# A change to a kernel

A Trainium2 kernel in raw Bass. Each change is traced through the code before it is run; then its result is given, and at the end why.

## The inputs

From the reference program:

~~~python
kernel_name = 'mk_vit_tower_d2_tok_img768_r4_accd10'
~~~

The reference program's inputs, by name, type and shape:

~~~text
x: float32 [4, 3, 224, 224]
L0_tok_conv_w: float32 [192, 3, 4, 4]
L0_tok_conv_b: float32 [192]
L0_tok_k_w: float32 [96, 192]
L0_tok_k_b: float32 [96]
L0_tok_v_w: float32 [96, 192]
L0_tok_v_b: float32 [96]
L0_tok_q_w: float32 [96, 192]
L0_tok_q_b: float32 [96]
L0_tok_proj_w: float32 [192, 96]
L0_tok_proj_b: float32 [192]
L0_attn_Wq: float32 [192, 64]
L0_attn_Wk: float32 [192, 64]
L0_attn_Wv: float32 [192, 192]
L0_attn_Wf: float32 [192, 64]
L0_attn_bf: float32 [64]
L0_attn_Wo: float32 [192, 192]
L0_attn_gamma: float32 [192]
L0_attn_beta: float32 [192]
L0_ffn_w1: float32 [192, 96]
L0_ffn_b1: float32 [96]
L0_ffn_w2: float32 [96, 8]
L0_ffn_b2: float32 [8]
L0_ffn_down_w: float32 [8, 192, 256]
L0_ffn_down_b: float32 [8, 256]
L0_ffn_up_w: float32 [8, 256, 192]
L0_ffn_gamma: float32 [192]
L0_ffn_beta: float32 [192]
L1_attn_w_qkv: float32 [576, 192]
L1_attn_w_proj: float32 [192, 192]
L1_attn_b_proj: float32 [192]
L1_ffn_w_in: float32 [1024, 192]
L1_ffn_g_in: float32 [192]
L1_ffn_w_out: float32 [192, 512]
L1_ffn_g_out: float32 [512]
~~~

## The kernel

This version passes the check below. Parts that the changes do not touch are left out, as marked.

~~~python
from contextlib import ExitStack
import concourse.bass as bass
from concourse import mybir
F32 = mybir.dt.float32
F32R = mybir.dt.float32r
BF16 = mybir.dt.bfloat16
U32 = mybir.dt.uint32
I32 = mybir.dt.int32
ACT = mybir.ActivationFunctionType
ALU = mybir.AluOpType
AX = mybir.AxisListType
B = 4
TOK = 3136
# ... lines 14 to 21 left out
NC = B * CPI
# ... lines 23 to 54 left out
def mixer_phase(nc, ins, h, bns, eye, held):
    with ExitStack() as ctx:
# ... lines 57 to 67 left out
        xq = sb("xq", [X1, TOK])
# ... lines 69 to 122 left out
        def _(sp):
# ... lines 124 to 130 left out
            sp.dma_start(xq[:, 0:CH], ins["xT"][0][:, 0:CH]).then_inc(xq_first, 16)
            for b in range(B):
# ... lines 133 to 144 left out
                sp.dma_start(xq[:, first:TOK], ins["xT"][b][:, first:TOK]).then_inc(xq_in, 16)
        @block.gpsimd
        def _(pool):
# ... lines 148 to 153 left out
            def split(b):
# ... lines 155 to 159 left out
                nc.gpsimd.tensor_tensor(xl[b % 2][:], x32[:], xh[b % 2][:].bitcast(F32),
                                        ALU.subtract).then_inc(x_split, 1)
# ... lines 162 to 197 left out
        def _(pe):
# ... lines 199 to 210 left out
            def make_y(g, b, c):
                pe.matmul(pmisc[0:XS, 0:CH], A2[:], xq[:, bass.ds(c * CH, CH)],
# ... lines 213 to 340 left out
        def _(dve):
# ... lines 342 to 375 left out
            def shift_y(g, first=False):
# ... lines 377 to 384 left out
                nc.vector.tensor_tensor(yl[:], ysum[:], yh[:].bitcast(F32), ALU.subtract).then_inc(y_shifted, 1)
# ... lines 386 to 416 left out
            nc.vector.tensor_tensor(xl[0][:], x32[:], xh[0][:].bitcast(F32), ALU.subtract).then_inc(x_split, 1)
# ... lines 418 to 436 left out
def finish_stats(nc, name, bns, mean, rstd, vtok, eps, held=(), own=None):
    with ExitStack() as ctx:
# ... lines 439 to 457 left out
        def _(dve):
            nc.vector.tensor_tensor(mean[:], bns[:, :, 1], bns[:, :, 4], ALU.add).then_inc(done, 1)
            nc.vector.tensor_tensor(dif[:], bns[:, :, 1], bns[:, :, 4], ALU.subtract).then_inc(done, 1)
# ... lines 461 to 478 left out
def attend_route_phase(nc, ins, h, bns, mean, rstd, minus, eye, held, gate, slot, shift, tile_e, tile_r, down,
# ... lines 480 to 484 left out
    with ExitStack() as ctx:
# ... lines 486 to 527 left out
        before = sb("before_in3", [T, T])
# ... lines 529 to 533 left out
        xr = [sb(f"xr3_{i}", [T, TPC, 256]) for i in range(G3)]
# ... lines 535 to 542 left out
        which = sb("which3", [T, TPC, E], U32)
# ... lines 544 to 569 left out
        names = ("w_in", "w_ready", "brow_mm", "minus_out", "xn_ready", "xtr_mm", "xn_half", "xH_out", "xL_out", "wx_in", "wx_high", "wx_low", "qk_mm", "ff_mm", "v_mm",
# ... lines 571 to 573 left out
        S = {n: sem(f"{n}_2") for n in names}
# ... lines 575 to 607 left out
        def _(pool):
# ... lines 609 to 631 left out
            def scatter(r, tiles):
                if 0 in tiles:
                    pool.wait_ge(R["idx_out"], r + 1)
                for q in tiles:
                    for k in range(2):
                        nc.gpsimd.indirect_dma_start(
                            rows_in, bass.IndirectOffsetOnAxis(ap=idx[r % G3][:, 2 * q + k:2 * q + k + 1], axis=0),
                            xr[r % G3][:, q, :], None).then_inc(scattered[r % G3], 16)
# ... lines 640 to 657 left out
        def _(pe):
# ... lines 659 to 668 left out
            def transpose_x(g):
# ... lines 670 to 676 left out
                mm.then_inc(S["xtr_mm"], 1)
# ... lines 678 to 748 left out
            def transpose_r(r):
# ... lines 750 to 753 left out
                for q in range(TPC):
                    for c in range(2):
                        mm = pe.transpose(ptr[0:KC, c, q * T:(q + 1) * T], xr[r % G3][:, q, c * KC:(c + 1) * KC],
# ... lines 757 to 819 left out
        def _(act):
            nc.scalar.preload_act_table_set("natural_log_exp_and_others")
            act.wait_ge(S["minus_out"], 1)
            def normalise(g, tiles):
                if 0 in tiles and g >= 2:
                    act.wait_ge(S["xtr_mm"], g - 1)
                for q in tiles:
                    t = g * TPC + q
                    ac = nc.scalar.activation(xn[g % 2][:, q, 0:D], h[:, t, :], ACT.Identity, bias=minus[:, t:t + 1],
# ... lines 829 to 833 left out
            def normalise_route(r, tiles):
# ... lines 835 to 838 left out
                x = xr[r % G3]
                for q in tiles:
                    t = r * TPC + q
                    ac = nc.scalar.activation(x[:, q, 0:D], h[:, t, :], ACT.Identity, bias=minus[:, t:t + 1],
# ... lines 843 to 850 left out
            def take_hidden(r):
                nc.scalar.preload_act_table(ACT.Gelu)
                act.wait_ge(R["r1_mm"], r + 1)
                nc.scalar.activation(r1[0:KC], prt, ACT.Gelu, bias=b1[:]).then_inc(R["r1_out"], 1)
# ... lines 855 to 861 left out
            def gate(g):
# ... lines 863 to 865 left out
                nc.scalar.activation(gates[:], gates[:], ACT.Ln, bias=1.0).then_inc(S["gate_out"], 1)
# ... lines 867 to 881 left out
            def high_x(g):
                act.wait_ge(S["xtr_mm"], g + 1)
# ... lines 884 to 942 left out
        def _(dve):
# ... lines 944 to 960 left out
            def low_x(g):
                dve.wait_ge(S["xH_out"], g + 1)
                nc.vector.tensor_tensor(xl[:], ptr[:, 0, 0:CH], xh[:, 0, :].bitcast(F32), ALU.subtract)
                nc.vector.tensor_tensor(xh[64:128, 1, :], ptr[64:128, 1, 0:CH], xh[64:128, 1, :].bitcast(F32),
                                        ALU.subtract).then_inc(S["xL_out"], 1)
# ... lines 966 to 994 left out
            def scan(g):
                dve.wait_ge(S["gate_out"], 2 * g + 2)
                nc.vector.tensor_tensor_scan(cum[:], ones[:], gates[:], 0.0 if g % CPI == 0 else tail[:],
                                             ALU.mult, ALU.subtract).then_inc(S["dvec"], 1)
# ... lines 999 to 1046 left out
            def softmax_head(r):
# ... lines 1048 to 1051 left out
                nc.vector.tensor_tensor(lg[:], logit, peak[:].broadcast_to([T, TPC, E]),
                                        ALU.subtract).then_inc(R["lg_out"], 1)
# ... lines 1054 to 1083 left out
            def split_low(half):
# ... lines 1085 to 1087 left out
                nc.vector.tensor_tensor(lo, lo.bitcast(F32), down[rows, :, half, :].bitcast(F32),
                                        ALU.subtract).then_inc(R["split"], 1)
            def map_tiles():
                nc.vector.tensor_copy(fill[:], run[0:1]).then_inc(R["map_out"], 1)
                nc.vector.tensor_tensor(count[:], run[:], region[:], ALU.subtract)
# ... lines 1093 to 1104 left out
                link(nc.vector.tensor_tensor(gone_t[:], steps[0:1], gone_t[:], ALU.subtract))
# ... lines 1106 to 1108 left out
                nc.vector.tensor_scalar(shift[:, 1:E], need[:, 0:E - 1], float(CH), float(REGION), ALU.mult,
                                        ALU.subtract)
            dve.wait_ge(S["wx_high"], 1)
            nc.vector.tensor_tensor(wxl[:, 0], wx[:, 0], wxh[:, 0].bitcast(F32), ALU.subtract)
            nc.vector.tensor_tensor(wxl[64:128, 1], wxh[64:128, 1].bitcast(F32), wxh[64:128, 1].bitcast(F32), ALU.subtract)
            nc.vector.tensor_tensor(wxl[0:64, 1], wx[0:64, 1], wxh[0:64, 1].bitcast(F32),
                                    ALU.subtract).then_inc(S["wx_low"], 1)
# ... lines 1116 to 1189 left out
def tile_phase(nc, ins, eye, down, slot, place, shift, tile_e, tile_r, rows_in, rows_out, held):
    with ExitStack() as ctx:
# ... lines 1192 to 1207 left out
        py = [ps(f"py3_{i}", [T, 2, 512]) for i in range(2)]
        names = ("w_in", "xtr_mm", "xT_out", "xL_out", "down_mm", "z_out", "zl_out", "up_mm", "y_out", "dvec", "high", "split")
        S = {n: sem(f"{n}_3b") for n in names}
# ... lines 1211 to 1226 left out
        def _(sp):
# ... lines 1228 to 1231 left out
            def load(t, i):
                src = rows(rows_in, t)
                if after(t, 2):
                    sp.wait_ge(S["w_in"], 16)
                    sp.wait_ge(S["xtr_mm"], t - 1)
# ... lines 1237 to 1261 left out
        def _(pe):
            def expert(t):
                return pe.value_load(tile_e[0:1, bass.ds(t, 1)], min_val=0, max_val=E - 1)
            def front(t, i, n):
# ... lines 1266 to 1271 left out
                mm.then_inc(S["xtr_mm"], 1)
# ... lines 1273 to 1310 left out
        def _(act):
            nc.scalar.preload_act_table(ACT.Gelu)
            act.wait_ge(S["w_in"], 16)
            def take_x(t, i):
                act.wait_ge(S["xtr_mm"], t + 1)
# ... lines 1316 to 1318 left out
            def gelu(t, i):
                e = act.value_load(tile_e[0:1, bass.ds(t, 1)], min_val=0, max_val=E - 1)
                for m in range(2):
                    bias = downb[:, bass.ds(2 * e + m, 1)]
# ... lines 1323 to 1326 left out
                    nc.scalar.activation(z[m][:], pz[m][:, 0:CH], ACT.Gelu, bias=bias)
                    nc.scalar.activation(zh[i][m][:], pz[m][:, 0:CH], ACT.Gelu, bias=bias).then_inc(S["z_out"], 1)
# ... lines 1329 to 1350 left out
        def _(pool):
            def tile(t, i, n, last=False, enter=True):
                for m in range(2):
# ... lines 1354 to 1356 left out
                    nc.gpsimd.tensor_tensor(zl[i][m][:], z[m][:], zh[i][m][:].bitcast(F32),
                                            ALU.subtract).then_inc(S["zl_out"], 1)
            tiles(pool, tile)
        @block.vector
        def _(dve):
            def take_low(t, i):
                dve.wait_ge(S["xT_out"], t + 1)
                nc.vector.tensor_tensor(xtl[i][:], ptr[:, 0, 0:CH], xth[i][:, 0, :].bitcast(F32), ALU.subtract)
                nc.vector.tensor_tensor(xth[i][64:128, 1, :], ptr[64:128, 1, 0:CH], xth[i][64:128, 1, :].bitcast(F32),
                                        ALU.subtract).then_inc(S["xL_out"], 1)
# ... lines 1367 to 1394 left out
            def split_low(half):
                dve.wait_ge(S["high"], half + 1)
                lo = upl[:, half * E:(half + 1) * E, :]
                nc.vector.tensor_tensor(lo, lo.bitcast(F32), uph[:, half * E:(half + 1) * E, :].bitcast(F32),
                                        ALU.subtract).then_inc(S["split"], 1)
# ... lines 1400 to 1404 left out
def linear_attention_phase(nc, ins, h, bns, rstd, minus, eye, gate, place, rows_out):
# ... lines 1406 to 1410 left out
    with ExitStack() as ctx:
# ... lines 1412 to 1455 left out
        names = ("e_in", "w_in", "w_ready", "xa_out", "half_out", "acc_out", "stat_out", "agg_out", "veps_out",
                 "rst_out", "off_out", "nrm_out", "dvec3", "hm_out", "stat4_out", "agg4_out", "veps4_out", "rst4_out",
                 "off4_out", "xn_ready", "xtr_mm", "xH_out", "xL_out", "xT_out", "qk_mm", "b_sum", "a_sum",
                 "g_mm", "g_out", "gt_mm", "gt_out", "t2_mm", "t2_out", "kv_mm", "kv_out", "m1_mm", "m1_out",
                 "wi_mm", "wi_out", "o_mm", "h_out", "dvec", "split")
        S = {n: sem(f"{n}_4") for n in names}
# ... lines 1462 to 1513 left out
        def _(pe):
            pe.wait_ge(S["w_in"], 16 * NW)
            pe.wait_ge(S["w_ready"], 4)
            def transposes(g):
# ... lines 1518 to 1525 left out
                mm.then_inc(S["xtr_mm"], 1)
# ... lines 1527 to 1632 left out
        def _(act):
            nc.scalar.preload_act_table(ACT.Abs)
            def rows_entered(g):
                for q in range(TPC):
                    t = g * TPC + q
                    ac = nc.scalar.activation(acc[g % 3][:, q, :], h[:, t, :], ACT.Identity, bias=minus[:, t:t + 1],
                                              scale=rstd[:, t:t + 1])
                ac.then_inc(S["xa_out"], 1)
            def rows_normed(g):
# ... lines 1642 to 1644 left out
                for q in range(TPC):
                    ac = nc.scalar.activation(yf[:, q, :], acc[g % 3][:, q, :], ACT.Identity, bias=off[:, q:q + 1],
                                              scale=rst[:, q:q + 1])
                ac.then_inc(S["nrm_out"], 1)
            def normalise(g):
# ... lines 1650 to 1652 left out
                for cols, src in ((slice(0, D), slice(0, D)), (slice(D, 256), slice(128, D))):
                    for q in range(TPC):
                        t = g * TPC + q
                        ac = nc.scalar.activation(xn[g % 2][:, q, cols], h[:, t, src], ACT.Identity,
                                                  bias=off4[:, q:q + 1], scale=rst4[:, q:q + 1])
                ac.then_inc(S["xn_ready"], 1)
            def high(g):
                act.wait_ge(S["xtr_mm"], g + 1)
# ... lines 1661 to 1695 left out
        def _(dve):
# ... lines 1697 to 1741 left out
            def low(g):
                dve.wait_ge(S["xH_out"], g + 1)
                nc.vector.tensor_tensor(xl[:], ptr[:, 0, 0:CH], xh[:, 0, :].bitcast(F32), ALU.subtract)
                nc.vector.tensor_tensor(xh[64:128, 1, :], ptr[64:128, 1, 0:CH], xh[64:128, 1, :].bitcast(F32),
                                        ALU.subtract).then_inc(S["xL_out"], 1)
# ... lines 1747 to 1798 left out
            def split_weights():
# ... lines 1800 to 1803 left out
                for dst, src in ((slice(0, D), slice(0, D)), (slice(D, 256), slice(D + 128, 2 * D)),
                                 (slice(256, 2 * D), slice(D, D + 128))):
                    nc.vector.tensor_tensor(wl[:, 0, dst], wT[:, 0, src], wh[:, 0, dst].bitcast(F32), ALU.subtract)
                    tt = nc.vector.tensor_tensor(wl[0:64, 1, dst], wT[0:64, 1, src], wh[0:64, 1, dst].bitcast(F32),
                                                 ALU.subtract)
# ... lines 1809 to 1852 left out
def bit_ffn_phase(nc, ins, h, bns, mean, rstd, var, eye, out):
    HID = 512
    MAGIC = 12582912.0
    with ExitStack() as ctx:
# ... lines 1857 to 1872 left out
        xg = sb("xg5", [T, TPC, D])
        xr = sb("xr5", [T, TPC, D])
        xq = sb("xq5", [T, TPC, D], BF16)
# ... lines 1876 to 1898 left out
        names = ("w_in", "w_ready", "wc", "wsum_mm", "xq_out", "xtr_mm", "xT_out", "in_mm", "up_mm", "sg_out", "y_out", "yg_out",
                 "ssq_out", "r2_in", "r2_out", "gin_in", "yq_out", "ytr_mm", "yT_out", "o_mm", "o_out", "stored", "dvec",
                 "dvec2", "xg_out", "am_out", "fac_in", "fac_out", "poolc", "d2_out", "xr_out", "yr_out", "s2_out", "ya_out")
        S = {n: sem(f"{n}_5") for n in names}
# ... lines 1903 to 1937 left out
        def _(pe):
# ... lines 1939 to 1944 left out
            def transpose_in(g):
                if g:
                    pe.wait_ge(S["xT_out"], g)
                pe.wait_ge(S["xq_out"], g + 1)
                for q in range(TPC):
                    for c in range(2):
                        mm = pe.transpose(pxt[:, c, q * T:(q + 1) * T], xq[:, q, c * KC:(c + 1) * KC], eyeb[0:T, 0:T])
                mm.then_inc(S["xtr_mm"], 1)
            def into(g, q):
                if g * TPC + q >= 2:
                    pe.wait_ge(S["y_out"], g * TPC + q - 1)
                for dst, o, done in ((pga, HID, "in_mm"), (pup, 0, "up_mm")):
                    for c in range(2):
                        mm = pe.matmul(dst[q % 2][0:T], xT[:, c, q * T:(q + 1) * T], winq[:, c, o:o + HID],
                                       start=(c == 0), stop=(c == 1))
                    mm.then_inc(S[done], 1)
            def transpose_y(g):
                pe.wait_ge(S["yq_out"], 2 * g + 2)
                for half in range(2):
                    for k in range(2):
                        for q in range(TPC):
                            mm = pe.transpose(pyt[:, half, k * CH + q * T:k * CH + (q + 1) * T],
                                              yq[:, q, (2 * half + k) * 128:(2 * half + k + 1) * 128], eyeb[0:T, 0:T])
                    mm.then_inc(S["ytr_mm"], 1)
            def enter(g):
                pe.wait_ge(S["xT_out"], g + 1)
                into(g, 0)
                into(g, 1)
            def outof(g, pair):
                if 2 * g + pair:
                    pe.wait_ge(S["o_out"], 2 * g + pair)
                pe.wait_ge(S["yT_out"], 2 * g + 2)
                for i in range(2):
                    q = 2 * pair + i
                    for k in range(4):
                        mm = pe.matmul(po[:, i * D:(i + 1) * D], yT[:, k, q * T:(q + 1) * T], woutq[:, k, :],
                                       start=(k == 0), stop=(k == 3), skip_group_check=True)
                mm.then_inc(S["o_mm"], 1)
            transpose_in(0)
            enter(0)
            for g in range(NC):
                if g:
                    transpose_y(g - 1)
                if g + 1 < NC:
                    transpose_in(g + 1)
                into(g, 2)
                into(g, 3)
                if g:
                    outof(g - 1, 0)
                    outof(g - 1, 1)
                if g + 1 < NC:
                    enter(g + 1)
            transpose_y(NC - 1)
            outof(NC - 1, 0)
            outof(NC - 1, 1)
        @block.scalar
        def _(act):
            act.wait_ge(S["fac_in"], 1)
            nc.scalar.activation(root[:], tmp[:], ACT.Sqrt).then_inc(S["fac_out"], 1)
            nc.scalar.preload_act_table(ACT.Silu)
            act.wait_ge(S["w_ready"], 2 + 3)
            def take_x(g):
                act.wait_ge(S["xtr_mm"], g + 1)
                nc.scalar.copy(xT[:, :, :], pxt[:, :, :]).then_inc(S["xT_out"], 1)
            def silu(g, q):
                act.wait_ge(S["in_mm"], g * TPC + q + 1)
                nc.scalar.activation(sg[q % 2][:], pga[q % 2][0:T], ACT.Silu, scale=dx[g % 2][:, q:q + 1]).then_inc(
                    S["sg_out"], 1)
            def squares(g, q):
                if g * TPC + q:
                    act.wait_ge(S["ssq_out"], g * TPC + q)
                if q == 0 and g:
                    act.wait_ge(S["r2_in"], g)
                act.wait_ge(S["y_out"], g * TPC + q + 1)
                nc.scalar.activation(junk[:], y[:, q, :], ACT.Square, accum_out=ssq[:, q:q + 1]).then_inc(
                    S["ssq_out"], 1)
            def scaled_y(g):
                act.wait_ge(S["s2_out"], g + 1)
                for q in (0, 1):
                    ac = nc.scalar.activation(yr[:, q, :], yg[:, q, :], ACT.Copy, bias=MAGIC, scale=s2[:, q:q + 1])
                ac.then_inc(S["ya_out"], 1)
            def whole_y(g, pair):
# ... lines 2027 to 2037 stand in the diff
            for g in range(NC):
                if g:
# ... lines 2040 to 2045 stand in the diff
                squares(g, 1)
                silu(g, 3)
                squares(g, 2)
                squares(g, 3)
                if g + 1 < NC:
                    take_x(g + 1)
                    silu(g + 1, 0)
                    silu(g + 1, 1)
            scaled_y(NC - 1)
            whole_y(NC - 1, 1)
            whole_y(NC - 1, 0)
            take_y(NC - 1)
        @block.vector
        def _(dve):
            def weigh_in(g):
                for q in range(TPC):
                    t = g * TPC + q
                    ins_ = nc.vector.scalar_tensor_tensor(xg[:, q, :], h[:, t, :], mean[:, t:t + 1], gin[:],
                                                          ALU.subtract, ALU.mult)
                ins_.then_inc(S["xg_out"], 1)
            def largest_in(g):
                dve.wait_ge(S["xg_out"], g + 1)
                nc.vector.tensor_reduce(am[:], xg[:], AX.X, ALU.max, apply_absolute_value=True).then_inc(S["am_out"], 1)
            step = [0]
            def link(ins):
                step[0] = step[0] + 1
                ins.then_inc(S["dvec"], 1)
                dve.wait_ge(S["dvec"], step[0])
            dve.wait_ge(S["w_ready"], 2)
            link(nc.vector.tensor_tensor(tmp[:], var[:], rstd[:], ALU.mult))
            link(nc.vector.tensor_tensor(tmp[:], tmp[:], rstd[:], ALU.mult))
            link(nc.vector.tensor_scalar(tmp[:], tmp[:], 1e-6, None, ALU.add))
            dve.sem_inc(S["fac_in"], 1)
            dve.wait_ge(S["fac_out"], 1)
            link(inverse_root(nc, dve, link, fac[:], tmp[:], root[:], tmp2[:]))
            nc.vector.tensor_tensor(fac[:], fac[:], rstd[:], ALU.mult).then_inc(S["w_ready"], 1)
            dve.wait_ge(S["gin_in"], 16)
            weigh_in(0)
            largest_in(0)
            dve.wait_ge(S["w_in"], 16 * NW)
            link(nc.vector.memset(wsum[:], 0.0))
            link(nc.vector.tensor_reduce(wsum[0:KC, 0:1], win[:], AX.XY, ALU.add, apply_absolute_value=True))
            nc.vector.tensor_reduce(wsum[:, 1:2], wout[:], AX.XY, ALU.add, apply_absolute_value=True).then_inc(S["wc"], 1)
            link(nc.vector.tensor_copy(eyeb[:], eye[:]))
            dve.wait_ge(S["wsum_mm"], 1)
            nc.vector.tensor_scalar(wsc[:, 0:1], pga[0][:, 0:1], 1.0 / (2 * HID * D), 1e-5, ALU.mult, ALU.max)
            link(nc.vector.tensor_scalar(wsc[:, 1:2], pup[0][:, 0:1], 1.0 / (HID * D), 1e-5, ALU.mult, ALU.max))
            link(nc.vector.reciprocal(wsc[:, 2:4], wsc[:, 0:2]))
            link(nc.vector.tensor_scalar(win[:], win[:], wsc[0:KC, 2:3], MAGIC, ALU.mult, ALU.add))
            link(nc.vector.tensor_scalar(win[:], win[:], MAGIC, 1.0, ALU.subtract, ALU.min))
            nc.vector.tensor_scalar(winq[:], win[:], -1.0, None, ALU.max).then_inc(S["w_ready"], 1)
            link(nc.vector.tensor_scalar(wout[:], wout[:], wsc[:, 3:4], MAGIC, ALU.mult, ALU.add))
            link(nc.vector.tensor_scalar(wout[:], wout[:], MAGIC, 1.0, ALU.subtract, ALU.min))
            nc.vector.tensor_scalar(woutq[:], wout[:], -1.0, None, ALU.max).then_inc(S["w_ready"], 1)
            dve.wait_ge(S["w_ready"], 5)
            scales = [0]
            def scale(ins):
                scales[0] = scales[0] + 1
                ins.then_inc(S["poolc"], 1)
                dve.wait_ge(S["poolc"], scales[0])
            def quant_in(g):
                dve.wait_ge(S["am_out"], g + 1)
                scale(nc.vector.tensor_tensor(am[:], am[:], fac[:, g * TPC:(g + 1) * TPC], ALU.mult))
                scale(nc.vector.tensor_scalar(am[:], am[:], 1e-5, 1.0 / 127, ALU.max, ALU.mult))
                nc.vector.tensor_scalar(dx[g % 2][:], am[:], wsc[0:T, 0:1], None, ALU.mult)
                scale(nc.vector.reciprocal(sx[:], am[:]))
                scale(nc.vector.tensor_tensor(sx[:], sx[:], fac[:, g * TPC:(g + 1) * TPC], ALU.mult))
# ... lines 2113 to 2122 stand in the diff
                    dve.wait_ge(S["ssq_out"], (g - 1) * TPC + q + 1)
                dve.wait_ge(S["up_mm"], g * TPC + q + 1)
                dve.wait_ge(S["sg_out"], g * TPC + q + 1)
                nc.vector.scalar_tensor_tensor(y[:, q, :], pup[q % 2][0:T], dx[g % 2][:, q:q + 1], sg[q % 2][:],
                                               ALU.mult, ALU.mult).then_inc(S["y_out"], 1)
            def mean_square(g):
                dve.wait_ge(S["ssq_out"], (g + 1) * TPC)
                nc.vector.tensor_scalar(ms2[:], ssq[:], 1.0 / HID, 1e-6, ALU.mult, ALU.add).then_inc(S["r2_in"], 1)
            def largest_y(g, pair):
                dve.wait_ge(S["yg_out"], g * TPC + 2 * pair + 2)
                nc.vector.tensor_reduce(am2[:, 2 * pair:2 * pair + 2], yg[:, 2 * pair:2 * pair + 2, :], AX.X, ALU.max,
                                        apply_absolute_value=True)
            halves = [0]
            def link2(ins):
                halves[0] = halves[0] + 1
                ins.then_inc(S["dvec2"], 1)
                dve.wait_ge(S["dvec2"], halves[0])
            def quant_y(g):
                dve.wait_ge(S["r2_out"], g + 1)
                dve.wait_ge(S["r2_in"], g + 1)
                if g:
                    dve.wait_ge(S["ya_out"], g)
                link2(nc.vector.tensor_copy(s2[:], r2[:]))
                link2(nc.vector.tensor_tensor(am2[:], am2[:], r2[:], ALU.mult))
                if g:
                    dve.wait_ge(S["o_out"], 2 * g)
                link2(nc.vector.tensor_scalar(am2[:], am2[:], 1e-5, 1.0 / 127, ALU.max, ALU.mult))
                link2(nc.vector.reciprocal(s2[:], am2[:]))
                nc.vector.tensor_scalar(d2[:], am2[:], wsc[0:T, 1:2], None, ALU.mult).then_inc(S["d2_out"], 1)
                nc.vector.tensor_tensor(s2[:], s2[:], r2[:], ALU.mult).then_inc(S["s2_out"], 1)
                dve.wait_ge(S["s2_out"], g + 1)
                if g:
                    dve.wait_ge(S["yq_out"], 2 * g)
                for q in (2, 3):
                    ins_ = nc.vector.tensor_scalar(yr[:, q, :], yg[:, q, :], s2[:, q:q + 1], MAGIC, ALU.mult, ALU.add)
                ins_.then_inc(S["yr_out"], 1)
            def result(g, pair):
                if pair == 0 and g:
                    dve.wait_ge(S["stored"], 16 * g)
                dve.wait_ge(S["d2_out"], g + 1)
                dve.wait_ge(S["o_mm"], 2 * g + pair + 1)
                for i in range(2):
                    q = 2 * pair + i
                    st = nc.vector.scalar_tensor_tensor(ho[:, q, :], po[:, i * D:(i + 1) * D], d2[:, q:q + 1],
                                                        h[:, g * TPC + q, :], ALU.mult, ALU.add)
                st.then_inc(S["o_out"], 1)
            quant_in(0)
            weigh_in(1)
            largest_in(1)
            for g in range(NC):
                if g + 1 < NC:
                    quant_in(g + 1)
                if g + 2 < NC:
                    weigh_in(g + 2)
                gated(g, 0)
                gated(g, 1)
                if g + 2 < NC:
                    largest_in(g + 2)
                gated(g, 2)
                largest_y(g, 0)
                gated(g, 3)
                if g:
                    result(g - 1, 0)
                mean_square(g)
                largest_y(g, 1)
                if g:
                    result(g - 1, 1)
                quant_y(g)
            result(NC - 1, 0)
            result(NC - 1, 1)
def vit_tower(nc, ins, out):
    with ExitStack() as ctx:
        sb, ps, sem = allocator(nc, ctx)
        h = sb("h", [T, NT, D])
        bns = sb("bns", [T, NT, 6])
        eye = sb("eye", [128, 128])
        mean = sb("mean", [T, NT])
        rstd = sb("rstd", [T, NT])
        var = sb("var", [T, NT])
        minus = sb("minus", [T, NT])
# ... lines 2203 to 2285 left out
~~~

## The check

Each version is built for the chip and then run in the instruction-level simulator with its race detector on. The run must end, and the outputs must be finite and agree with the reference within bounds. A version can fail by a data race, a semaphore race, a deadlock, NaN or inf, wrong values, a read of memory that it has not written, or a refusal by the build. The simulator fills memory that was never written with NaN and refuses most reads of bytes that still belong to an earlier tile. The race detector takes semaphore waits and drains, with what follows from them, as order. Queue order serves between TensorE's matmuls and transposes, except in the row-tile case below; on another engine it does not order a compute instruction's write after an earlier compute instruction's read, whatever the distance. It also counts as data races, when nothing orders them, two engines on one PSUM bank and 32-partition quadrant, reads included; two matmuls from different row tiles of one tiling mode into one bank and quadrant; and two Pool instructions in which different Q7 cores both read or both write the same 16 partitions, the cores being counted from each operand's start partition. A wait on an engine's compute instruction covers its earlier compute instructions. Most reads of SBUF or PSUM bytes last written under another tensor's name are refused, padding included.

## Change 1, to the kernel above

~~~diff
--- before.py
+++ after.py
@@ -2027,11 +2027,17 @@
                 act.wait_ge(S[("ya_out", "yr_out")[pair]], g + 1)
                 nc.scalar.activation(yq[:, 2 * pair:2 * pair + 2, :], yr[:, 2 * pair:2 * pair + 2, :],
                                      ACT.Copy, bias=-MAGIC).then_inc(S["yq_out"], 1)
+            def whole_x(g):
+                act.wait_ge(S["xr_out"], g + 1)
+                if g:
+                    act.wait_ge(S["xtr_mm"], g)
+                nc.scalar.activation(xq[:], xr[:], ACT.Copy, bias=-MAGIC).then_inc(S["xq_out"], 1)
             def take_y(g):
                 for half in range(2):
                     act.wait_ge(S["ytr_mm"], 2 * g + half + 1)
                     nc.scalar.copy(yT[:, 2 * half:2 * half + 2, :],
                                    pyt[:, half, 0:2 * CH].rearrange("p (k c) -> p k c", k=2)).then_inc(S["yT_out"], 1)
+            whole_x(0)
             take_x(0)
             silu(0, 0)
             silu(0, 1)
@@ -2040,6 +2046,9 @@
                     scaled_y(g - 1)
                     whole_y(g - 1, 1)
                     whole_y(g - 1, 0)
+                if g + 1 < NC:
+                    whole_x(g + 1)
+                if g:
                     take_y(g - 1)
                 squares(g, 0)
                 silu(g, 2)
@@ -2113,10 +2122,6 @@
                 for q in range(TPC):
                     ins_ = nc.vector.tensor_scalar(xr[:, q, :], xg[:, q, :], sx[:, q:q + 1], MAGIC, ALU.mult, ALU.add)
                 ins_.then_inc(S["xr_out"], 1)
-                dve.wait_ge(S["xr_out"], g + 1)
-                if g:
-                    dve.wait_ge(S["xtr_mm"], g)
-                nc.vector.tensor_scalar(xq[:], xr[:], MAGIC, None, ALU.subtract).then_inc(S["xq_out"], 1)
             def gated(g, q):
                 if g:
                     dve.wait_ge(S["yg_out"], (g - 1) * TPC + q + 1)
~~~

### Trace

1. The hunks.
- Hunk 1 adds `whole_x(g)` on ScalarE. It waits on `xr_out >= g+1` and, for g>0, on `xtr_mm >= g`. It reads `xr`, writes `xq` (BF16) with `ACT.Copy, bias=-MAGIC`, and increments `xq_out`. `whole_x(0)` is called before `take_x(0)`.
- Hunk 2 inserts `whole_x(g + 1)` into the ScalarE loop between `whole_y(g - 1, 0)` and `take_y(g - 1)`.
- Hunk 3 removes from `quant_in` on VectorE the waits on `xr_out >= g+1` and `xtr_mm >= g`, and the subtract that read `xr`, wrote `xq` and incremented `xq_out`.

2. Operands and values. `xr` and `xq` are SBUF tiles of [T, TPC, D]. `whole_y` already uses the same form on ScalarE with an immediate bias. `xr - MAGIC` in fp32 gives a small integer, which is exact in bf16, as in the removed line. The tiles are legal ScalarE operands and the values are unchanged.

3. Counts. `xq_out` gets one increment from `whole_x(0)` and one from each of `whole_x(1..NC-1)`, all on ScalarE. `transpose_in(g)` waits for g+1, which is met only by `whole_x(g)`. `xr_out` gets one increment per `quant_in`, and `whole_x(g)` waits for g+1, so the read of `xr` follows its write.

4. Is `xq` overwritten while TensorE reads it? `whole_x(g)` waits on `xtr_mm >= g`, the increment on the last transpose of `transpose_in(g-1)`. That line closes it.

5. Is there a cycle of waits? `whole_x(0)` needs `w_ready >= 5` and `quant_in(0)`, and neither depends on later ScalarE work. In trip g, `whole_x(g+1)` needs `quant_in(g+1)`, which VectorE issues at the head of its trip g, after `quant_y(g-1)`. `quant_y(g-1)` waits on `ya_out >= g-1` and `yq_out >= 2g-2`, both from ScalarE trip g-1, and on `o_out >= 2g-2`, from VectorE's own `result(g-2, ·)`. `xtr_mm >= g+1` comes from `transpose_in(g)`, which is in TensorE trip g-1. TensorE trip g runs `transpose_y(g-1)` (needs `yq_out >= 2g`, issued before `whole_x(g+1)`), then `transpose_in(g+1)`, which needs `xT_out >= g+1` and `xq_out >= g+2`. `take_y(g-1)` needs only `transpose_y(g-1)`. No cycle appears in the printed lines.

6. `xr` is a single buffer. Its reader has moved to ScalarE, and its writer stays on VectorE. What orders the write of `xr` in `quant_in(g+1)` after the read in `whole_x(g)`? In the first trips, VectorE runs `quant_in(0)`, `weigh_in(1)`, `largest_in(1)`, `quant_in(1)`.
- `weigh_in(1)` has no wait.
- `largest_in(1)` waits on `xg_out >= 2`, a VectorE increment.
- `quant_in(1)` waits on `am_out >= 2` and on `poolc`, again VectorE increments.
- `quant_in(1)` then writes `xr[:, q, :]`. The diff context follows the last `scale(...)` line directly, so no other wait stands before that write.

None of these waits is on `xq_out`, `xtr_mm` or any ScalarE or TensorE increment after `whole_x(0)`. Before the change the reader was a VectorE instruction, so the later waits on `xg_out`, `am_out` and `poolc` covered it, since a wait on an engine's compute instruction covers its earlier compute instructions. Those waits say nothing about ScalarE. The Trainium skill, in "Trainium Architecture — The Big Picture", states that the engines run independently and synchronize only through semaphores. The read of `xr` in `whole_x(0)` and the write in `quant_in(1)` are unordered.

7. Middle and last trips for `xr`. The write in `quant_in(g+1)` for g>=1 follows `gated(g-1, 3)`, which waits on `sg_out >= (g-1)*TPC + 4`, that is `silu(g-1, 3)`. On ScalarE that instruction comes after `whole_x(g)` in trip g-1, so the wait covers the read. For g=2, `gated(1, 3)` covers `whole_x(2)` before `quant_in(3)`, and the last trip, `quant_in(NC-1)`, is covered the same way. Only the pair in step 6 is open.

8. The other removed wait. The old `xr_out >= g+1` wait also ordered `weigh_in`'s write of `xg` after VectorE's own read of `xg` in the `xr` lines. Now `quant_in(0)` ends with `tensor_scalar(xr..., xg[:, q, :], ...)`, and `weigh_in(1)` writes `xg[:, 0, :]` as the next instruction with no wait between them. Under the check, queue order on VectorE does not order a write after an earlier read. The same pair recurs in each trip that has both calls, with `quant_in(g+1)` followed directly by `weigh_in(g+2)`. The write of `sx` in the next `quant_in` is covered by `am_out`. `xg` is left open.

9. Weighing. Counts match, no cycle forms, and the operands are legal, so the build should accept the kernel and the run should reach this phase. The first fault met is the write of `xg` in `weigh_in(1)` after the read in `quant_in(0)`, which is unordered on every schedule. The `xr` pair of step 6 follows shortly after. Both are data races, and the detector is expected to report one before any wrong value reaches the output.

Verdict before the run: it fails with a data race (chance of passing: 3 in 100).

### Result

The version failed with a data race.

~~~text
RaceCondition: Single-core race (core 0)
WRITE(xg5) without proper synchronization with prior op READ(xg5) which is DVE instruction #4384, but this WRITE is only synchronized with DVE instructions through #4383.
Prior Instruction I-23344 : DVE TensorScalarPtr wait:S[poolc_5]>=4 out=[dt.float32@xr5_set:[[768, 112], [1, 192]]] in=[dt.float32@xg5_set:[[768, 112], [1, 192]], dt.float32@sx5_set:[[4, 112], [1, 1]], 12582912] op0=AluOpType.mult reverse0=False op1=AluOpType.add reverse1=False apply_transpose=False is_tensor_scalar_addr=False is_scalar_tensor_tensor=False is_tensor_tensor_scan=False negate_second_output=False 
Current Instruction I-23348 : DVE TensorScalarPtr out=[dt.float32@xg5_set:[[768, 112], [1, 192]]] in=[dt.float32@h_set+768:[[21504, 112], [1, 192]], dt.float32@mean_set+4:[[112, 112], [1, 1]], dt.float32@gin5_set:[[192, 112], [1, 192]]] op0=AluOpType.subtract reverse0=False op1=AluOpType.mult reverse1=False apply_transpose=False is_tensor_scalar_addr=False is_scalar_tensor_tensor=True is_tensor_tensor_scan=False negate_second_output=False 
~~~

## Trying a fix

Step 8 found it: instruction #4384 is the last `xg` read of `quant_in(0)`, and I-23348 is the first write of `weigh_in(1)`, ordered only through #4383. `weigh_in` needs its own `xr_out` wait. The second hazard, step 6's `xr`, needs an `xq_out` wait before the `xr` writes.

~~~diff
--- before.py
+++ after.py
@@ -2068,4 +2068,6 @@
         def _(dve):
             def weigh_in(g):
+                if g:
+                    dve.wait_ge(S["xr_out"], g)
                 for q in range(TPC):
                     t = g * TPC + q
@@ -2120,4 +2122,6 @@
                 scale(nc.vector.reciprocal(sx[:], am[:]))
                 scale(nc.vector.tensor_tensor(sx[:], sx[:], fac[:, g * TPC:(g + 1) * TPC], ALU.mult))
+                if g:
+                    dve.wait_ge(S["xq_out"], g)
                 for q in range(TPC):
                     ins_ = nc.vector.tensor_scalar(xr[:, q, :], xg[:, q, :], sx[:, q:q + 1], MAGIC, ALU.mult, ALU.add)
~~~

Before `weigh_in(g)`, `xr_out >= g` covers every `xg` read of `quant_in(g-1)`. Before the `xr` writes of `quant_in(g)`, `xq_out >= g` covers `whole_x(g-1)`. The new risk is a cycle, but `whole_x(g-1)` needs only `quant_in(g-1)` and older transposes and `quant_y` results, so none forms. No count changes. What remains is a left-out line that leaned on the removed waits, which seems unlikely. Chance of passing: 91 in 100.

The patched version passed the check.

The patched version passed, so no cycle forms; it was not run on a chip. It cures both races, though no run tested either wait alone. "the last `xg` read" is false: #4384 is the first, carrying `poolc_5>=4`. "needs only" leaves out earlier ScalarE work, such as `squares` waiting on `y_out`. The absence of left-out dependants was a guess. By step 7 the `xq_out` wait adds order only at g = 1, because later `xr` writes already follow `whole_x` through the `sg_out` waits of `gated`.

## Why change 1 failed

The rule is the check's: off TensorE, queue order does not order a compute instruction's write after an earlier compute instruction's read. Before the change, `dve.wait_ge(S["xr_out"], g + 1)`, placed for the subtract into `xq`, also covered the reads of `xg`.

The second race, on `xr`, was not reached by the first run. It crosses two engines, which the Trainium skill, "Trainium Architecture — The Big Picture", says synchronize only through semaphores; it could corrupt `xq` on a chip (not run). The Trainium skill, "VectorE: DVE Perf Modes", measures a same-engine read-after-write hazard; the `xg` pair is a write after a read, so its harm on a chip is unsettled.

The trace in hindsight. Step 8 decided it, by listing what the removed `xr_out` wait also covered; step 9 ranked that pair first, as the message confirms. Steps 6 and 7 hold by the printed lines, though no message reports the `xr` race. Step 7 used TPC = 4, whose definition is left out; the message's stride of 768 over rows of 192 confirms it. Step 5 left aside the left-out producers of `r2_out` and `yg_out`; the patched version, with the same ScalarE order and more waits, shows no cycle in the simulator. It also settles step 2: `whole_x` builds and the values agree.

To carry over. When an instruction moves from one engine to another and its waits go with it, list every later access that those waits also ordered after earlier ones, and check that the moved instruction's read of its source and write of its result are still ordered, by a wait or a drain or by what follows from one (or, between TensorE's matmuls and transposes outside the row-tile case, by queue order), with the accesses before and after them.
